# A change to a kernel

A Trainium2 kernel in raw Bass. Each change is traced through the code before it is run; then its result is given, and at the end why.

## The inputs

From the reference program:

~~~python
kernel_name = 'mk_gps_d2_gnn_r8_24d7ae'
~~~

The reference program's inputs, by name, type and shape:

~~~text
x: float32 [1250, 768]
src: int32 [40000]
dst: int32 [40000]
edge_weight: float32 [40000]
L0_gnn_W1: float32 [768, 768]
L0_gnn_a_src1: float32 [8, 96]
L0_gnn_a_dst1: float32 [8, 96]
L0_gnn_b1: float32 [768]
L0_gnn_W2: float32 [768, 768]
L0_gnn_a_src2: float32 [1, 768]
L0_gnn_a_dst2: float32 [1, 768]
L0_gnn_b2: float32 [768]
L0_mix_W_qkv: float32 [2304, 768]
L0_mix_W_proj: float32 [768, 768]
L0_mix_b_proj: float32 [768]
L0_ffn_Wg: float32 [768, 8]
L0_ffn_W1: float32 [8, 768, 384]
L0_ffn_b1: float32 [8, 384]
L0_ffn_W2: float32 [8, 384, 768]
L0_ffn_b2: float32 [8, 768]
L1_gnn_Wd: float32 [768, 24]
L1_gnn_bd: float32 [24]
L1_gnn_Wu: float32 [24, 768]
L1_gnn_bu: float32 [768]
L1_gnn_W1: float32 [768, 256]
L1_gnn_b1: float32 [256]
L1_gnn_W2: float32 [256, 768]
L1_gnn_b2: float32 [768]
L1_mix_w_qkv: float32 [768, 2304]
L1_mix_w_proj: float32 [768, 768]
L1_mix_ln_in_g: float32 [768]
L1_mix_ln_in_b: float32 [768]
L1_mix_ln_out_g: float32 [768]
L1_mix_ln_out_b: float32 [768]
L1_ffn_w1: float32 [256, 768, 16]
L1_ffn_w2: float32 [768, 256, 16]
~~~

## The kernel

This version passes the check below. Parts that the changes do not touch are left out, as marked.

~~~python
from contextlib import ExitStack
import concourse.bass as bass
from concourse import mybir
ALU = mybir.AluOpType
ACT = mybir.ActivationFunctionType
AXX = mybir.AxisListType.X
F32 = mybir.dt.float32
I32 = mybir.dt.int32
BF16 = mybir.dt.bfloat16
FP16 = mybir.dt.float16
STAGE = 99
NODES, D, EDGES = 1250, 768, 40000
P = 128
TILE = 125
NT = NODES // TILE
KT = D // P
HALF = D // 2
HEADS, HC = 8, D // 8
FH, FD = 12, 64
EXP, DF = 8, 384
# ... lines 21 to 23 left out
LN_EPS = 1e-5
SPAN = 0.2
SPLINE_H = 8.0 / 13.0
FAR = -1.0e30
COLS = [(0, 312), (624, 313)]
# ... lines 29 to 32 left out
LAST = NODES_P - WIN
# ... lines 34 to 41 left out
ORDER = (0, 3, 1, 2)
TAU = P
ERING = 3
# ... lines 45 to 50 stand in the diff
def query_at(m):
    return 3 + (m - 5) // 6 if m % 6 == 5 and m < 5 + 6 * (QUERIES - 3) else None
def value_at(m):
    return (m - 58) // 2 if m % 2 == 0 and 58 <= m < 58 + 2 * NT else None
def make_plan():
    packets, pieces, last, place = {}, {}, {}, []
    ring, turn, fill = [[0, 1, 2, 3]], [0], [0] * 4
# ... lines 58 to 61 left out
        packets[key] = len(packets)
# ... lines 63 to 91 left out
    ring[0] = [0, 1, 2]
    token_major("mv", ("mWv", 0), ("mWv", 1))
    packet("mP", slot=3)
    ring[0] = [0, 1]
# ... lines 96 to 114 left out
    ring[0] = [0, 1, 2]
# ... lines 116 to 144 left out
    ring[0] = [0, 1, 2, 3]
# ... lines 146 to 207 left out
def build(nc: bass.Bass, A, out):
    packets, pieces, last, packet_at = make_plan()
    with ExitStack() as ctx:
        def sem(name):
            return ctx.enter_context(nc.semaphore(name))
        R_ACC, R_XT, R_CT, R_AA, R_H, R_WS = 7680, 7500, 7680, 12800, 7760, 7680
        arena = ctx.enter_context(nc.sbuf_tensor("arena", [P, R_ACC + R_XT + R_CT + R_AA + R_H + R_WS], F32))
# ... lines 215 to 220 left out
        ct_r = region(R_ACC + R_XT, R_CT)
        aa_r = region(R_ACC + R_XT + R_CT, R_AA)
        h_r = region(R_ACC + R_XT + R_CT + R_AA, R_H)
        ws_r = region(R_ACC + R_XT + R_CT + R_AA + R_H, R_WS)
        acc = acc_r.rearrange("p (t d) -> p t d", t=NT)[0:TILE]
        xT = xt_r[:, 0:KT * NODES].rearrange("p (k n) -> p k n", k=KT)
        H = h_r[0:TILE, 0:NT * D].rearrange("p (t d) -> p t d", t=NT)
        at = [0]
# ... lines 229 to 232 left out
        ident = cut(128)
# ... lines 234 to 236 left out
        mv = cut(NT * 2)[0:TILE].rearrange("p (t s) -> p t s", t=NT)
        stdv = cut(NT)[0:TILE]
        rstd = cut(NT)[0:TILE]
# ... lines 240 to 260 left out
        def ecut(n):
            eo[0] += n
            assert eo[0] <= R_XT
            return xt_r[:, eo[0] - n:eo[0]]
# ... lines 265 to 268 left out
        w_p = [ecut(ECOLS) for _ in range(3)]
        w_f = ecut(ECOLS)
        w_16 = ecut(ECOLS // 2).bitcast(BF16)
        group = ecut(ECOLS)
        member = ecut(ECOLS)
        offset = ecut(ECOLS)
        viol = ecut(ECOLS)
        spot_of = ecut(ECOLS)
# ... lines 277 to 283 stand in the diff
        grid = ecut(NB)
        raw = ecut(9 * P).rearrange("p (a r e) -> p a r e", a=3, r=3)
# ... lines 286 to 288 left out
        CT = ct_r[0:TILE, 0:6400].bitcast(FP16).rearrange("p (t n) -> p t n", t=NT)
        WA = aa_r[0:TILE, :].rearrange("p (t n) -> p t n", t=NT)
        mK = acc
# ... lines 292 to 330 left out
        def rcut(n):
            ro[0] += n
            assert ro[0] <= R_WS
            return ws_r[:, ro[0] - n:ro[0]]
        wg = rcut(KT * EXP).rearrange("p (k e) -> p k e", k=KT)
        pr, rank, cw, chosen, pref, posf, ptmp = (rcut(NT * EXP)[0:TILE].rearrange("p (t e) -> p t e", t=NT)
                                                  for _ in range(7))
        seen = rcut((NT + 1) * EXP)[0:TILE].rearrange("p (t e) -> p t e", t=NT + 1)
        above, tie = (rcut(EXP * EXP)[0:TILE].rearrange("p (e f) -> p e f", e=EXP) for _ in range(2))
        rsum = rcut(NT)[0:TILE]
        rmax = rcut(NT)[0:TILE]
        csum = rcut(NT)[0:TILE]
# ... lines 343 to 350 stand in the diff
        under = ws_r[:, 7104:7168].rearrange("p (e f) -> p e f", e=EXP)
        rooms = ws_r[:, 7168:7176]
        sizes = ws_r[:, 7176:7176 + FULL]
        taus = ws_r[:, 7186:7186 + NTAU]
        full = rcut(EXP * FULL).rearrange("p (e n) -> p e n", e=EXP)
        ntau = rcut(EXP)
        sums = rcut(EXP * EXP).rearrange("p (e f) -> p e f", e=EXP)
        ends = rcut(EXP)
        begin = rcut(EXP)
        past = ws_r[:, 7214:7214 + NTAU * (EXP + 1)].rearrange("p (t e) -> p t e", t=NTAU)
        isexp = rcut(NTAU * EXP).rearrange("p (t e) -> p t e", t=NTAU)
        btmp = rcut(NTAU * EXP).rearrange("p (t e) -> p t e", t=NTAU)
        b1t = rcut(NTAU * 3).rearrange("p (t f) -> p t f", t=NTAU)
        eidf = rcut(NTAU)
# ... lines 365 to 385 stand in the diff
        w1c = ws_r[:, 4844:4844 + KT * HID].rearrange("p (k n) -> p k n", k=KT)
        wu = ws_r[0:RANK, 6380:6380 + D]
        wuT = ws_r[:, 7150:7150 + KT * (RANK + 1)].rearrange("p (k r) -> p k r", k=KT)
        WF = ws_r[0:RANK + 1, 7300:7300 + HID]
        uT = ct_r[0:RANK + 1, 5100:5100 + NODES]
        G1 = ct_r[0:TILE, 0:NT * HID].rearrange("p (t c) -> p t c", t=NT)
        G2 = ct_r[0:TILE, 5120:5120 + NT * HID].rearrange("p (t c) -> p t c", t=NT)
        agT = ct_r[:, 2560:2560 + 2 * NODES].rearrange("p (k n) -> p k n", k=2)
# ... lines 394 to 427 left out
        def ev(name):
            if name not in events:
                events[name] = sem("ev_" + name)
            return events[name]
# ... lines 432 to 444 left out
            def step(self, ins):
                ins.then_inc(self.semaphore, 1)
                self.n += 1
                return ins
            def settle(self):
                self.engine.wait_ge(self.semaphore, self.n)
# ... lines 451 to 467 left out
        def _(sp):
            def load(dst, src, name):
                sp.dma_start(dst, src, allow_slow_non_contiguous=(name == "cols")).then_inc(ev(name), 16)
# ... lines 471 to 490 left out
            WT = {"mWk": (A["mixT"], D), "mWv": (A["mixT"], 2 * D), "mWq": (A["mixT"], 0), "mWp": (A["projT"], 0),
# ... lines 492 to 495 left out
            def send(key):
# ... lines 497 to 503 left out
                if name in WT:
                    t, lo = WT[name]
                    dst, src = wslot[n % 3].rearrange("p (k n) -> p k n", k=KT), square(t, lo + HALF * key[1])
                elif name == "cW2":
                    dst = wslot[n % 3][:, 0:2 * D].rearrange("p (k n) -> p k n", k=2)
# ... lines 509 to 516 stand in the diff
            sp.dma_start(A["spill_w"][0:120], WA[0:120]).then_inc(ev("spill"), 16)
            sp.dma_start(A["spill_w"][120:TILE], WA[120:TILE]).then_inc(ev("spill"), 16)
            sp.wait_ge(ev("ln_xn"), NT)
            load(w2f, A["L0_gnn_W2"].rearrange("(k p) n -> p k n", p=P), "w2f")
            sp.wait_ge(ev("deg_sum"), 1)
            for w, n in enumerate(("src", "dst")):
                load(a2row[:, w, :], A[f"L0_gnn_a_{n}2"].rearrange("h c -> (h c)").partition_broadcast(P), "w2f")
# ... lines 524 to 544 left out
            sp.wait_ge(ev("E_in"), (HEADS + 1) * NT)
            load(wg, A["L0_ffn_Wg"].rearrange("(k p) e -> p k e", p=P), "wg")
            sp.wait_ge(ev("choice_zero"), 1)
            load(b2m[0:EXP], A["L0_ffn_b2"], "b2m")
            sp.wait_ge(packet_ready, packets["agg2", NT - 1] + 1)
            def expert(t):
                e = sp.value_load(eidi[0:1, t:t + 1], min_val=0, max_val=EXP - 1)
                if t >= ERING:
                    sp.wait_ge(packet_ready, packets["sh", t - ERING, 2] + 1)
                sp.dma_start(w1s[t % ERING], A["L0_ffn_W1"][bass.ds(e, 1)].rearrange("e (k p) n -> p (e k) n", p=P))\
                    .then_inc(ev(f"w1_{t % ERING}"), 16)
                if t >= ERING:
                    sp.wait_ge(packet_ready, packets["so", t - ERING] + 1)
                sp.dma_start(w2s[t % ERING], A["L0_ffn_W2"][bass.ds(e, 1)].rearrange("e (k p) n -> p (e k) n", p=P))\
                    .then_inc(ev(f"w2_{t % ERING}"), 16)
# ... lines 560 to 566 stand in the diff
            sp.wait_ge(ev("scattered"), 16 * 2 * NT)
            dispatched(0)
            dispatched(1)
            expert(1)
            for t in range(2, NTAU):
                dispatched(t)
                expert(t)
            load(wd, A["L1_gnn_Wd"].rearrange("(k p) r -> p k r", p=P), "wd")
            load(wu, A["L1_gnn_Wu"], "wd")
# ... lines 576 to 581 stand in the diff
            send(("cW2",))
            send(("vWk", 0))
            sp.wait_ge(packet_ready, packets["cg", NT - 1] + 1)
            send(("vWk", 1))
            sp.wait_ge(ev("rowb_used"), 4)
            load(rowb[0:TILE], A["L1_gnn_b2"].partition_broadcast(TILE), "rowb")
# ... lines 588 to 598 left out
            for key in order:
                if key[0] == "kW1":
# ... lines 601 to 612 left out
                    if key == ("kW1", 0, 0):
                        sp.wait_ge(packet_ready, packets["T", "x4", NT - 1] + 1)
# ... lines 615 to 629 left out
            for i in range(NT):
                sp.wait_ge(ev("final"), i + 1)
                sp.dma_start(outv[:, i, :], acc[:, i, :]).then_inc(ev("out"), 16)
            sp.wait_ge(ev("out"), 16 * NT)
        @block.gpsimd
        def _(pool):
# ... lines 636 to 645 left out
            own.step(pool.iota(spots, [[1, SPOTS]], base=0, channel_multiplier=0,
                               allow_small_or_imprecise_dtypes=True))
            own.step(pool.iota(within, [[1, TILE]], base=0, channel_multiplier=0,
                               allow_small_or_imprecise_dtypes=True))
            own.step(pool.iota(grid, [[WIN, NB]], base=0, channel_multiplier=0,
                               allow_small_or_imprecise_dtypes=True))
            own.step(pool.iota(centre, [[-2, NCP]], base=15, channel_multiplier=0,
                               allow_small_or_imprecise_dtypes=True))
# ... lines 654 to 660 left out
            pool.sem_inc(ev("counted"), 4)
# ... lines 662 to 668 left out
            def spread(row, src, name):
                pool.dma_start(row, src.partition_broadcast(P)).then_inc(ev(name), 16)
# ... lines 671 to 701 left out
            own.step(pool.iota(rooms, [[ROOM, EXP]], base=0, channel_multiplier=0,
                               allow_small_or_imprecise_dtypes=True))
            own.step(pool.iota(sizes, [[TAU, FULL]], base=0, channel_multiplier=0,
                               allow_small_or_imprecise_dtypes=True))
            own.step(pool.iota(taus, [[1, NTAU]], base=0, channel_multiplier=0,
                               allow_small_or_imprecise_dtypes=True))
            own.step(pool.memset(past[:, :, 0:1], 1.0))
            own.settle()
            own.step(pool.affine_select(out=before, in_=before, compare_op=ALU.is_gt, fill=0.0, base=0,
                                        pattern=[[1, P]], channel_multiplier=-1))
            own.step(pool.affine_select(out=under, in_=under, compare_op=ALU.is_gt, fill=0.0, base=0,
                                        pattern=[[1, EXP], [-1, EXP]], channel_multiplier=0))
            own.settle()
            pool.affine_select(out=upto, in_=upto, compare_op=ALU.is_ge, fill=0.0, base=0,
                               pattern=[[1, EXP], [-1, EXP]], channel_multiplier=0).then_inc(ev("tables"), 1)
            pool.wait_ge(packet_ready, packets["h2", NT - 1] + 1)
# ... lines 718 to 741 stand in the diff
            def take_slot(*key):
                g = packets[key]
# ... lines 744 to 826 left out
            def columns(g, n, rows, terms):
                lo, w = COLS[n]
# ... lines 829 to 891 left out
            token_tile("mv", 0, xT, a, b)
            kv = take_slot("mP")
            for i in range(1, NT):
                token_tile("mv", i, xT, a, b)
# ... lines 896 to 923 left out
            for m in range(HEADS * NT):
# ... lines 925 to 927 left out
                pe.wait_ge(ev("A_in"), m + 1)
# ... lines 929 to 981 left out
            def turn_input(i):
                pe.wait_ge(ev("ln_xf"), i + 1)
# ... lines 984 to 990 stand in the diff
                g = take_slot("logit", i)
                for k in range(KT):
# ... lines 993 to 995 left out
            ones = onesc[0:TILE].broadcast_to([TILE, P])
# ... lines 997 to 1001 left out
            pe.wait_ge(ev("A_in"), HEADS * NT + NT)
# ... lines 1003 to 1041 left out
            def turned(t):
                pe.wait_ge(ev(f"xs_{t % ERING}"), 16 * (t // ERING + 1))
# ... lines 1044 to 1049 left out
            for t in range(NTAU):
                pe.wait_ge(ev(f"w1_{t % ERING}"), 16 * (t // ERING + 1))
# ... lines 1052 to 1060 left out
                pe.wait_ge(ev(f"w2_{t % ERING}"), 16 * (t // ERING + 1))
# ... lines 1062 to 1158 left out
            def spline(f, n):
# ... lines 1160 to 1163 left out
                lo, wd_ = COLS[n]
# ... lines 1165 to 1213 left out
        def _(act):
# ... lines 1215 to 1240 left out
            norms = [0]
            def root():
                norms[0] += 1
                act.wait_ge(ev("var"), norms[0])
                act.activation(stdv, stdv, ACT.Sqrt).then_inc(ev("std"), 1)
            def root_of(i):
                norms[0] += 1
                act.wait_ge(ev("var"), norms[0])
                act.activation(stdv[:, i:i + 1], stdv[:, i:i + 1], ACT.Sqrt).then_inc(ev("std"), 1)
            def turned_tile(s, i, dst):
                g = take(act, "T", s, i)
                leave(g, dst[:, :, i * TILE:i * TILE + TILE].rearrange("p (b k) n -> p b k n", b=2),
                      banks(g, 375).rearrange("p b (k n) -> p b k n", k=3))
# ... lines 1254 to 1261 left out
            act.wait_ge(ev("xs_zero"), 16)
# ... lines 1263 to 1268 left out
                    turned_tile("xn", 0, xT)
                if i + 1 < NT:
                    turned_tile("xn", i + 1, xT)
# ... lines 1272 to 1302 left out
            def exponentials(m):
# ... lines 1304 to 1312 left out
                if m >= 2:
                    act.wait_ge(ev("A_in"), m - 1)
                d = drow[h % 2]
                own.step(act.activation(AT[m % AHEAD], d[0][0:TILE], ACT.Exp, bias=alS[:, i, h:h + 1]))
                act.activation(e2[m % 2], d[1][0:TILE], ACT.Exp, bias=alS2[:, i, h:h + 1]).then_inc(ev("E_in"), 1)
# ... lines 1318 to 1345 left out
            def exponentials2(i):
                first, second = drow2[0][0:TILE], drow2[1][0:TILE]
# ... lines 1348 to 1352 left out
                if i < NT - 1:
                    own.step(act.activation(AT2[i], first, ACT.Exp, bias=alS[:, i, 0:1]))
                    act.activation(buf, second, ACT.Exp, bias=alS2[:, i, 0:1]).then_inc(ev("E_in"), 1)
                else:
                    own.step(act.activation(buf, second, ACT.Exp, bias=alS2[:, i, 0:1]))
                    own.settle()
                    act.activation(AT2[i], first, ACT.Exp, bias=alS[:, i, 0:1]).then_inc(ev("E_in"), 1)
# ... lines 1360 to 1369 left out
            def gate(i):
# ... lines 1371 to 1374 left out
                act.activation(pr[:, i, :], pr[:, i, :], ACT.Exp, accum_out=rsum[:, i:i + 1]).then_inc(ev("pexp"), 1)
# ... lines 1376 to 1389 left out
            act.wait_ge(ev("b1t"), 1)
            for t in range(NTAU):
                for f in range(3):
                    g = take(act, "sh", t, f)
                    leave(g, hTt[t % 2][:, f, :], slot(g)[:, 0:TAU], ACT.Relu, bias=b1t[:, t, f:f + 1])
                if t + 1 < NTAU:
                    turned(t + 1)
            def low_rank(n):
                g = take(act, "ad", n)
# ... lines 1399 to 1417 stand in the diff
                g = take(act, "T", s, i)
                for k in range(KT):
                    o = slot(g)[:, 512 * (k // 3) + TILE * (k % 3):512 * (k // 3) + TILE * (k % 3) + TILE]
                    ins = act.activation(dst[:, k, i * TILE:i * TILE + TILE], o, ACT.Identity,
                                         bias=gb_c[:, w + 1, k:k + 1], scale=gb_c[:, w, k:k + 1])
# ... lines 1423 to 1428 left out
            for f in range(2):
                for n in range(2):
                    g = take(act, "cb", f, n)
                    lo, w = COLS[n]
                    leave(g, agT[:, f, lo:lo + 2 * w].rearrange("p (b n) -> p b n", b=2), banks(g, w))
            def squared(g, norm, i):
# ... lines 1435 to 1454 left out
            def query_norm(i):
                g = take(act, "vq", i)
                act.wait_ge(ev("q_norm"), i)
                squared(g, rq, i).then_inc(ev("q_norm"), 1)
# ... lines 1459 to 1468 left out
            for i in range(NT):
# ... lines 1470 to 1472 left out
                    turned_tile("x4", i - 2, xT)
# ... lines 1474 to 1476 left out
                if i == NT - 2:
# ... lines 1478 to 1481 left out
                    act.activation(knq[0][:, FIRST], kv_[0][:, FIRST], ACT.Square).then_inc(ev("squares_h"), 1)
            turned_tile("x4", NT - 2, xT)
            turned_tile("x4", NT - 1, xT)
            emptied(act, "T", "x4", NT - 1)
            for q in range(KT * 4):
# ... lines 1487 to 1494 left out
                act.activation(knq[e][:, s], kv_[e][:, s], ACT.Square).then_inc(ev("squares"), 1)
            def from_spline(n):
                g = take(act, "s1", 0, n)
                lo, w = COLS[n]
# ... lines 1499 to 1504 left out
            for i in range(NT):
# ... lines 1506 to 1512 left out
                for r in range(4):
                    own.step(act.activation(ts[:, 250 * r:250 * r + 250].rearrange("p (c n) -> p c n", c=2),
                                            h1T[:, :, i * TILE:i * TILE + TILE], ACT.Identity,
                                            bias=centre[:, 6 + r:7 + r], scale=1.0 / SPLINE_H))
# ... lines 1517 to 1523 left out
                act.activation(tb, tv, ACT.Relu, bias=onesc, scale=-1.0).then_inc(ev("dist2"), 1)
# ... lines 1525 to 1529 left out
                act.activation(tnq, tv, ACT.Square).then_inc(ev("squares2"), 1)
        @block.vector
        def _(dve):
            own = Tally(dve, dve_step)
            def chain(ins):
                own.step(ins)
                own.settle()
# ... lines 1537 to 1568 left out
            dve.tensor_reduce(flagf[:, 0:1], viol[:, 0:ET], AXX, ALU.add).then_inc(ev("viol"), 1)
# ... lines 1570 to 1591 left out
            def spotted(par, spot):
                for u in range(SPREAD):
                    dve.tensor_scalar(oh_spot[:, par, u, :], spots, spot(u), None, ALU.is_equal).then_inc(ev("hot"), 1)
            def add_block(s, b):
                at = dve.value_load(basei[0:1, bass.ds(b, 1)], min_val=0, max_val=LAST)
                c = bass.ds(at, WIN)
                v = ps[0:TILE, s, :].rearrange("p (k n) -> p k n", k=2)[:, :, 0:SPOTS].rearrange("p k (j w) -> p k j w", j=NT)
                dve.wait_ge(ev("counted"), b + 4)
                dve.tensor_tensor(CT[:, :, c], v[:, 0], CT[:, :, c], ALU.add).then_inc(ev("counted"), 1)
# ... lines 1601 to 1617 left out
            norms = [0]
            def statistics(i, src):
                for c in range(2):
                    own.step(dve.bn_stats(st[:, i, c, :], src[:, i, c * HALF:c * HALF + HALF]))
                own.settle()
                chain(dve.bn_aggr(mv[:, i, :], st[:, i].rearrange("p c s -> p (c s)")))
                dve.tensor_scalar(stdv[:, i:i + 1], mv[:, i, 1:2], LN_EPS, None, ALU.add).then_inc(ev("var"), 1)
                norms[0] += 1
                return norms[0]
            dve.wait_ge(ev("cleared"), 1)
            steps = own.n
            with dve.If(flag == 0):
# ... lines 1630 to 1643 left out
                counted = [statistics(0, acc), statistics(1, acc)]
# ... lines 1645 to 1647 left out
            with dve.Else():
                dve.wait_ge(ev("x"), 32)
                counted = [statistics(0, acc), statistics(1, acc)]
# ... lines 1651 to 1660 left out
            dve.wait_ge(ev("counted"), NB + 4)
            dve.wait_ge(ev("added"), NB + 4)
            dve.memset(flagf[0:1, 2:3], 0.0).then_inc(ev("adj_all"), 1)
            def layer_norm(s, src, dst, free=None):
# ... lines 1665 to 1671 left out
                dve.tensor_scalar(stdv, mv[:, :, 1], LN_EPS, None, ALU.add).then_inc(ev("var"), 1)
                norms[0] += 1
                dve.wait_ge(ev("std"), norms[0])
                chain(dve.reciprocal(rstd, stdv))
                if free:
                    dve.wait_ge(*free)
                for i in range(NT):
                    dve.tensor_scalar(dst[:, i, :], src[:, i, :], mv[:, i, 0:1], rstd[:, i:i + 1],
                                      ALU.subtract, ALU.mult).then_inc(ev("ln_" + s), 1)
# ... lines 1681 to 1687 stand in the diff
            def add_packet(i, *key, scalar=1.0):
                g = take(dve, *key)
                give(dve.scalar_tensor_tensor(out=two(acc[:, i, :]), in0=banks(g, HALF)[0:TILE], scalar=scalar,
                                              in1=two(acc[:, i, :]), op0=ALU.mult, op1=ALU.add), g)
# ... lines 1692 to 1695 left out
            def add_bias_row():
                bias_row()
                dve.tensor_tensor(acc, acc, rowb[0:TILE].unsqueeze(1).broadcast_to([TILE, NT, D]), ALU.add)\
                   .then_inc(ev("rowb_used"), 1)
                dve.wait_ge(ev("rowb_used"), rowbs[0])
# ... lines 1701 to 1707 stand in the diff
                dve.wait_ge(ev("exp_in"), exps[0])
                chain(dve.tensor_scalar(e, e, 1.0, None, ALU.min))
                w = e.shape[-1] // 2
                give(dve.scalar_tensor_tensor(out=two(dst), in0=banks(g, w)[0:e.shape[0]], scalar=0.0, in1=two(e),
                                              op0=ALU.max, op1=ALU.add), g)
            def logits(i):
                for w in range(2):
                    own.step(dve.tensor_tensor(prod[:, w, :].rearrange("p (h c) -> p h c", h=HEADS), H97[:, i, :, 0:HC],
# ... lines 1716 to 1736 left out
            def weigh(m):
# ... lines 1738 to 1740 left out
                dve.scalar_tensor_tensor(out=a, in0=a, scalar=1.0, in1=CT[:, m % NT, 0:NODES],
                                         op0=ALU.min, op1=ALU.mult).then_inc(ev("A_in"), 1)
            dve.wait_ge(ev("arow"), 32)
            for i in range(NT):
# ... lines 1745 to 1748 left out
                if 1 <= i < 5:
                    if i == 1:
                        dve.wait_ge(ev("spill"), 32)
                    lo, n = ((5, 5), (3, 2), (2, 1), (1, 1))[i - 1]
# ... lines 1753 to 1762 left out
            for j in range(NT):
                for q in range(3):
                    g = take(dve, "neg", j, q)
                    n = 4 if q < 2 else 2
                    src = slot(g)[0:TILE, 0:252].bitcast(FP16).rearrange("p (i n) -> p i n", i=4)[:, 0:n, 0:TILE]
                    dst = negA[:, j, 500 * q:500 * q + TILE * n].rearrange("p (i n) -> p i n", i=n)
                    give(dve.tensor_scalar(dst, src, 0.0, FAR, ALU.is_equal, ALU.mult), g)
            gone(dve, "neg", NT - 1, 2)
            dve.tensor_copy(rz, stdv).then_inc(ev("neg_done"), 1)
# ... lines 1772 to 1785 left out
            def segments(n):
# ... lines 1787 to 1790 left out
                if j == NT - 1:
                    dve.tensor_copy(rz, stdv).then_inc(ev("smx"), 1)
# ... lines 1793 to 1807 left out
            def query(u):
                p, n = u // 2, u % 2
                lo, w = COLS[n]
# ... lines 1811 to 1831 left out
            dve.tensor_copy(rz, stdv).then_inc(ev("P_in"), 1)
# ... lines 1833 to 1844 left out
            def value(i):
# ... lines 1846 to 1859 left out
                dve.tensor_copy(rk, stdv).then_inc(ev("ln_y"), 1)
# ... lines 1861 to 1892 left out
            for i in range(NT):
# ... lines 1894 to 1896 left out
                if i == NT - 3:
                    dve.tensor_copy(rz, stdv).then_inc(ev("rowb_used"), 1)
# ... lines 1899 to 1919 left out
            for i in range(NT):
                dve.wait_ge(ev("E_in"), HEADS * NT + i + 1)
# ... lines 1922 to 1924 left out
                dve.scalar_tensor_tensor(out=a, in0=a, scalar=1.0, in1=CT[:, i, 0:NODES],
                                         op0=ALU.min, op1=ALU.mult).then_inc(ev("A_in"), 1)
            add_bias_row()
            def gate(i):
# ... lines 1929 to 1942 left out
                dve.tensor_scalar(chosen[:, i, :], rank[:, i, :], 1.5, None, ALU.is_lt).then_inc(ev("chosen"), 1)
# ... lines 1944 to 1951 left out
            def slots(i):
                g = take(dve, "prefix", i)
                give(dve.tensor_copy(pref[:, i, :], slot(g)[0:TILE, 0:EXP]), g)
                emptied(dve, "prefix", i)
                chain(dve.tensor_tensor(posf[:, i, :], pref[:, i, :], rooms[0:TILE], ALU.add))
                for k in range(2):
# ... lines 1958 to 1963 stand in the diff
            for j in range(NT):
                if j >= 2:
# ... lines 1966 to 1973 left out
                own.step(dve.scalar_tensor_tensor(out=acc[:, j, 0:385], in0=slot(g)[0:TILE, 0:385],
                                                  scalar=rz[:, j:j + 1], in1=acc[:, j, 0:385],
                                                  op0=ALU.mult, op1=ALU.add))
                give(dve.scalar_tensor_tensor(out=acc[:, j, 385:D], in0=slot(g)[0:TILE, 512:512 + 383],
                                              scalar=rz[:, j:j + 1], in1=acc[:, j, 385:D],
# ... lines 1979 to 1985 stand in the diff
            g = take(dve, "counts")
            give(dve.tensor_tensor(full, slot(g)[:, 0:EXP].unsqueeze(2).broadcast_to([P, EXP, FULL]),
                                   sizes.unsqueeze(1).broadcast_to([P, EXP, FULL]), ALU.is_gt), g)
            emptied(dve, "counts")
            chain(dve.tensor_reduce(ntau, full, AXX, ALU.add))
            chain(dve.tensor_tensor(sums, ntau.unsqueeze(1).broadcast_to([P, EXP, EXP]), upto, ALU.mult))
            chain(dve.tensor_reduce(ends, sums, AXX, ALU.add))
            chain(dve.tensor_tensor(begin, ends, ntau, ALU.subtract))
            chain(dve.tensor_tensor(past[:, :, 1:EXP + 1], ends.unsqueeze(1).broadcast_to([P, NTAU, EXP]),
                                    taus.unsqueeze(2).broadcast_to([P, NTAU, EXP]), ALU.is_le))
            chain(dve.tensor_reduce(eidf, past[:, :, 1:EXP + 1], AXX, ALU.add))
            chain(dve.tensor_scalar(eidf, eidf, EXP - 1.0, None, ALU.min))
            dve.tensor_copy(eidi, eidf).then_inc(ev("map"), 1)
            chain(dve.tensor_tensor(isexp, past[:, :, 0:EXP], past[:, :, 1:EXP + 1], ALU.subtract))
# ... lines 2000 to 2008 stand in the diff
                give(dve.tensor_tensor(two(acc[:, i, :]), banks(g, HALF)[0:TILE], two(acc[:, i, :]), ALU.add), g)
            dve.wait_ge(ev("cols"), 16 * 7)
# ... lines 2011 to 2039 stand in the diff
            own.settle()
            emptied(dve, "wuT")
# ... lines 2042 to 2057 stand in the diff
            dve.tensor_scalar(stdv, hs, LN_EPS, None, ALU.add).then_inc(ev("var"), 1)
            norms[0] += 1
            dve.wait_ge(ev("std"), norms[0])
            chain(dve.reciprocal(hs, stdv))
            for i in range(NT):
                take(dve, "T", "x3", i)
                dve.tensor_scalar(H[:, i, :], H[:, i, :], hs[:, i:i + 1], None, ALU.mult).then_inc(ev("ln_hin"), 1)
# ... lines 2065 to 2097 left out
            for i in range(NT):
                g = take(dve, "vq", i)
                dve.wait_ge(ev("q_norm"), i + 1)
                give(dve.tensor_tensor(two(H[:, i, :]), banks(g, HALF)[0:TILE], two(kvrow), ALU.mult), g)
                emptied(dve, "vq", i)
                for c in range(2):
                    own.step(dve.bn_stats(st[:, i, c, :], H[:, i, c * HALF:c * HALF + HALF]))
                own.step(dve.tensor_scalar(rq[:, i:i + 1], rq[:, i:i + 1], 1e-24, LN_EPS, ALU.max, ALU.mult))
                own.settle()
# ... lines 2107 to 2113 stand in the diff
                before = {0: 5, 1: 7, 2: 5, 3: 7}[f % 4]
                if f - before >= 0:
                    dve.wait_ge(ev("s1_mm"), f - before + 1)
# ... lines 2117 to 2133 left out
            def middle(q, s, done):
                f, x, of = 4 * q, xT[:, q // 4, s], knq[q % 2][:, s]
# ... lines 2136 to 2139 left out
                masked(feat[place(f + 2)][:, s], x, (q % 4 - 1.5) * SPLINE_H, ALU.is_lt, inner).then_inc(ev(done), 1)
                dve.wait_ge(ev(done), f + 3)
                masked(inner, x, (q % 4 - 1.5) * SPLINE_H, ALU.is_ge, inner).then_inc(ev(done), 1)
# ... lines 2143 to 2149 stand in the diff
                    pulse(0, FIRST, "squares_h")
                    outer(0, FIRST, "basis_h")
                if i == NT - 1:
                    middle(0, FIRST, "basis_h")
            take(dve, "T", "x4", NT - 1)
            emptied(dve, "T", "x4", NT - 1)
# ... lines 2156 to 2163 left out
            def from_spline(n):
                g = take(dve, "s1", 1, n)
                lo, w = COLS[n]
# ... lines 2167 to 2222 left out
~~~

## The check

Each version is built for the chip and then run in the instruction-level simulator with its race detector on. The run must end, and the outputs must be finite and agree with the reference within bounds. A version can fail by a data race, a semaphore race, a deadlock, NaN or inf, wrong values, a read of memory that it has not written, or a refusal by the build. The simulator fills memory that was never written with NaN and refuses most reads of bytes that still belong to an earlier tile. The race detector takes semaphore waits and drains, with what follows from them, as order. Queue order serves between TensorE's matmuls and transposes, except in the row-tile case below; on another engine it does not order a compute instruction's write after an earlier compute instruction's read, whatever the distance. It also counts as data races, when nothing orders them, two engines on one PSUM bank and 32-partition quadrant, reads included; two matmuls from different row tiles of one tiling mode into one bank and quadrant; and two Pool instructions in which different Q7 cores both read or both write the same 16 partitions, the cores being counted from each operand's start partition. A wait on an engine's compute instruction covers its earlier compute instructions. Most reads of SBUF or PSUM bytes last written under another tensor's name are refused, padding included.

## Change 1, to the kernel above

~~~diff
--- before.py
+++ after.py
@@ -45,6 +45,7 @@
 NTAU = (2 * NODES + EXP * (TAU - 1)) // TAU
 FULL = -(-NODES // TAU)
 ROOM = FULL * TAU
+ROW = 768 + 2
 AHEAD = 4
 QUERIES = 2 * KT
 SHIFTED = 3
@@ -277,7 +278,7 @@
         spot8 = ecut(2 * SPREAD).rearrange("p (b t) -> p b t", b=2)
         out8 = ecut(SPREAD)
         off8 = ecut(SPREAD)
-        zero16 = ecut(256).bitcast(BF16)
+        zero16 = ecut(ROW // 2).bitcast(BF16)
         base = ecut(NB + 1)
         shift = ecut(NB)
         basei = ecut(NB).bitcast(I32)
@@ -343,8 +344,12 @@
         csum0 = rcut(1)
         slotf = rcut(2 * NT)[0:TILE].rearrange("p (k t) -> p k t", k=2)
         sloti = rcut(2 * NT)[0:TILE].bitcast(I32).rearrange("p (k t) -> p k t", k=2)
-        yslotf = rcut(2 * NT)[0:TILE].rearrange("p (k t) -> p k t", k=2)
-        ysloti = rcut(2 * NT)[0:TILE].bitcast(I32).rearrange("p (k t) -> p k t", k=2)
+        total = rcut(NT)[0:TILE]
+        ssq = rcut(NT)[0:TILE]
+        nmu = rcut(NT)[0:TILE]
+        ptab = rcut(1)
+        spare = rcut(NTAU)
+        home = rcut(2)
         share = rcut(2 * NT)[0:TILE].rearrange("p (k t) -> p k t", k=2)
         before = ws_r[:, 6912:7040]
         upto = ws_r[:, 7040:7104].rearrange("p (e f) -> p e f", e=EXP)
@@ -365,21 +370,25 @@
         eidi = rcut(NTAU).bitcast(I32)
         rowf = rcut(NTAU)
         rowi = rcut(NTAU).bitcast(I32)
+        rowp = rcut(NTAU)
+        desti = rcut(NTAU).bitcast(I32)
         cwT = rcut(NODES)
         b2m = rcut(D)
         assert ro[0] <= 4700
-        xf = ct_r[0:TILE, 0:NT * D].rearrange("p (t d) -> p t d", t=NT)
+        X0 = R_ACC + R_XT + R_CT - NT * ROW
+        xf_all = arena[0:TILE, X0:X0 + NT * ROW].rearrange("p (t d) -> p t d", t=NT)
+        xf = [xf_all[:, NT - 1 - t, :] for t in range(NT)]
         xfT = [aa_r[:, 750 * n:750 * n + 750].rearrange("p (k n) -> p k n", k=KT) for n in range(2)]
         w1s = [r[:, 0:2304].rearrange("p (k n) -> p k n", k=KT) for r in (aa_r[:, 0:4608], aa_r[:, 4608:9216], h_r)]
         w2s = [r[:, 2304:4608].rearrange("p (k n) -> p k n", k=3) for r in (aa_r[:, 0:4608], aa_r[:, 4608:9216], h_r)]
-        xs2 = [aa_r[:, 9216 + D * n:9984 + D * n] for n in range(ERING)]
+        xs2 = [aa_r[:, 9216 + ROW * n:9216 + ROW * n + ROW] for n in range(ERING)]
         xsT = [ct_r[:, D * n:D * n + D].rearrange("p (k n) -> p k n", k=KT) for n in range(2)]
         hTt = [ct_r[:, 1536 + HALF * n:1920 + HALF * n].rearrange("p (f n) -> p f n", f=3) for n in range(2)]
         yb = [ct_r[:, 4608 + D * n:4608 + D * n + D] for n in range(3)]
         back = [[H[:, t, :] for t in range(NT)],
                 [aa_r[0:TILE, D * t:D * t + D] for t in range(NT)]]
-        xs_d = nc.dram_tensor("xs_rows", (EXP * ROOM, D), F32).ap()
-        y_d = nc.dram_tensor("y_rows", (NTAU * TAU, D), F32).ap()
+        xs_d = nc.dram_tensor("xs_rows", (EXP * ROOM + TAU, ROW), F32).ap()
+        z_d = nc.dram_tensor("z_rows", (1 + 2 * NODES + NTAU * TAU, D), F32).ap()
         nmean = rcut(NT)[0:TILE]
         assert ro[0] <= 4700
         wd = ws_r[:, 4700:4700 + KT * RANK].rearrange("p (k r) -> p k r", k=KT)
@@ -509,8 +518,8 @@
                     src = A["L1_gnn_W2"].rearrange("(k p) n -> p k n", p=P)
                 sp.dma_start(dst, src).then_inc(piece_in[n % 3], 16)
             sp.wait_ge(ev("consts"), 1)
-            load(xs_d.rearrange("(p q) (c n) -> p (q c) n", p=P, c=3),
-                 zero16.bitcast(F32).unsqueeze(1).broadcast_to([P, 3 * EXP * ROOM // P, 256]), "xs_zero")
+            load(xs_d.rearrange("(p q) (c n) -> p (q c) n", p=P, c=2),
+                 zero16.bitcast(F32).unsqueeze(1).broadcast_to([P, 2 * (EXP * ROOM + TAU) // P, ROW // 2]), "xs_zero")
             for key in order[0:3]:
                 send(key)
             sp.wait_ge(ev("adj_all"), 1)
@@ -560,7 +569,8 @@
             def dispatched(t):
                 if t >= ERING:
                     sp.wait_ge(packet_ready, packets["sT", t - ERING] + 1)
-                r = sp.value_load(rowi[0:1, t:t + 1], min_val=0, max_val=EXP * ROOM - TAU)
+                    sp.wait_ge(ev("dest"), t - ERING + 1)
+                r = sp.value_load(rowi[0:1, t:t + 1], min_val=0, max_val=EXP * ROOM)
                 sp.dma_start(xs2[t % ERING], xs_d[bass.ds(r, TAU)]).then_inc(ev(f"xs_{t % ERING}"), 16)
             sp.wait_ge(ev("map"), 2)
             expert(0)
@@ -576,6 +586,12 @@
             load(w1c, A["L1_gnn_W1"].rearrange("(k p) n -> p k n", p=P), "wd")
             sp.wait_ge(ev("rowb_used"), 3)
             load(rowb[0:TILE, 0:HID], A["L1_gnn_b1"].partition_broadcast(TILE), "rowb")
+            for q in range(3):
+                sp.wait_ge(ev(f"y_out{q}"), 16 * len(range(q, NTAU, 3)))
+            for t in range(NT):
+                for k in range(2):
+                    lo = 1 + k * NODES + t * TILE
+                    sp.dma_start(back[k][t], z_d[lo:lo + TILE]).then_inc(ev(f"back{t}"), 16)
             sp.wait_ge(ev("ln_x3"), NT)
             load(WA[0:120], A["spill_w"][0:120], "wa_back")
             load(WA[120:TILE], A["spill_w"][120:TILE], "wa_back")
@@ -718,24 +734,27 @@
             pool.wait_ge(ev("E_in"), (HEADS + 1) * NT)
             own.step(pool.memset(cwT, 0.0))
             own.step(pool.memset(b2m, 0.0))
+            pool.wait_ge(ev("A_in"), (HEADS + 1) * NT)
+            own.step(pool.iota(ptab, [[0, 1]], base=0, channel_multiplier=1,
+                               allow_small_or_imprecise_dtypes=True))
+            own.step(pool.iota(spare, [[TAU, NTAU]], base=1 + NODES, channel_multiplier=1,
+                               allow_small_or_imprecise_dtypes=True))
+            own.step(pool.iota(xf_all[:, :, D], [[-TILE, NT]], base=1 + (NT - 1) * TILE, channel_multiplier=1,
+                               allow_small_or_imprecise_dtypes=True))
             own.settle()
             pool.memset(csum0, 0.0).then_inc(ev("choice_zero"), 1)
             for t in range(NT):
                 pool.wait_ge(ev("slots"), t + 1)
                 for k in range(2):
                     pool.indirect_dma_start(out=xs_d, out_offset=bass.IndirectOffsetOnAxis(ap=sloti[:, k, t:t + 1], axis=0),
-                                            in_=xf[:, t, :], in_offset=None).then_inc(ev("scattered"), 16)
+                                            in_=xf[t], in_offset=None).then_inc(ev("scattered"), 16)
             for n in range(NTAU):
                 emptied(pool, "so", n)
-                pool.dma_start(y_d[n * P:n * P + P], yb[n % 3]).then_inc(ev(f"y_out{n % 3}"), 16)
+                pool.wait_ge(ev("dest"), n + 1)
+                pool.indirect_dma_start(out=z_d, out_offset=bass.IndirectOffsetOnAxis(ap=desti[:, n:n + 1], axis=0),
+                                        in_=yb[n % 3], in_offset=None).then_inc(ev(f"y_out{n % 3}"), 16)
             for q in range(3):
                 pool.wait_ge(ev(f"y_out{q}"), 16 * len(range(q, NTAU, 3)))
-            pool.wait_ge(ev("b1t"), 1)
-            for t in range(NT):
-                for k in range(2):
-                    pool.indirect_dma_start(out=back[k][t], out_offset=None, in_=y_d,
-                                            in_offset=bass.IndirectOffsetOnAxis(ap=ysloti[:, k, t:t + 1], axis=0))\
-                        .then_inc(ev(f"back{t}"), 16)
             pool.memset(uT, 1.0).then_inc(ev("u_ones"), 1)
         @block.tensor
         def _(pe):
@@ -984,7 +1003,7 @@
                 g = take_slot("T", "xf", i)
                 for k in range(KT):
                     o = slot(g)[:, 512 * (k // 3) + TILE * (k % 3):512 * (k // 3) + TILE * (k % 3) + TILE]
-                    mm = pe.transpose(o, xf[:, i, k * P:k * P + P], ident[0:TILE, 0:TILE])
+                    mm = pe.transpose(o, xf[i][:, k * P:k * P + P], ident[0:TILE, 0:TILE])
                 ready(mm)
             def logit(i):
                 emptied(pe, "T", "xf", i)
@@ -1399,19 +1418,23 @@
                 lo, w = COLS[n]
                 leave(g, uT[0:RANK, lo:lo + 2 * w].rearrange("p (b n) -> p b n", b=2), banks(g, w)[0:RANK],
                       ACT.Relu, bias=bd_c[0:RANK])
+            def squares(i):
+                act.wait_ge(ev("centred"), i + 1)
+                act.activation(H[:, i, :], acc[:, i, :], ACT.Square, bias=nmu[:, i:i + 1], accum_out=ssq[:, i:i + 1])\
+                   .then_inc(ev("squared"), 1)
             def normalised(i):
-                root_of(i)
                 act.wait_ge(ev("shifted"), i + 1)
                 act.activation(H[:, i, :], acc[:, i, :], ACT.Identity, bias=nmean[:, i:i + 1], scale=rstd[:, i:i + 1])\
                    .then_inc(ev("ln_x3"), 1)
-            normalised(0)
-            for i in range(NT):
-                if i + 1 < NT:
-                    normalised(i + 1)
-                turned_tile("x3", i, xT)
-                if i == 6:
-                    act.wait_ge(ev("u_ones"), 1)
-                    low_rank(0)
+            for i in range(NT):
+                squares(i)
+                root_of(i)
+                if i >= 1:
+                    turned_tile("x3", i - 1, xT)
+                normalised(i)
+            turned_tile("x3", NT - 1, xT)
+            act.wait_ge(ev("u_ones"), 1)
+            low_rank(0)
             low_rank(1)
             act.wait_ge(ev("cols"), 16 * 7)
             def turned_affine(s, i, dst, w):
@@ -1681,7 +1704,7 @@
             def normal(s, i, n, src, dst):
                 dve.wait_ge(ev("std"), n)
                 chain(dve.reciprocal(rstd[:, i:i + 1], stdv[:, i:i + 1]))
-                dve.tensor_scalar(dst[:, i, :], src[:, i, :], mv[:, i, 0:1], rstd[:, i:i + 1],
+                dve.tensor_scalar(dst, src[:, i, :], mv[:, i, 0:1], rstd[:, i:i + 1],
                                   ALU.subtract, ALU.mult).then_inc(ev("ln_" + s), 1)
             def two(a):
                 return a.rearrange("p (b n) -> p b n", b=2)
@@ -1701,7 +1724,7 @@
             for i in range(NT):
                 if 1 <= i and i + 1 < NT:
                     counted.append(statistics(i + 1, acc))
-                normal("xn", i, counted[i], acc, H)
+                normal("xn", i, counted[i], acc, H[:, i, :])
             exps = [0]
             def feature_map(g, e, dst):
                 exps[0] += 1
@@ -1958,6 +1981,7 @@
                     chain(dve.scalar_tensor_tensor(out=ptmp[:, i, :], in0=rank[:, i, :], scalar=float(k),
                                                    in1=posf[:, i, :], op0=ALU.is_equal, op1=ALU.mult))
                     chain(dve.tensor_reduce(slotf[:, k, i:i + 1], ptmp[:, i, :], AXX, ALU.add))
+                chain(dve.tensor_copy(xf[i][:, D + 1:D + 2], slotf[:, 0, i:i + 1]))
                 dve.tensor_copy(sloti[:, :, i:i + 1], slotf[:, :, i:i + 1]).then_inc(ev("slots"), 1)
             dve.wait_ge(ev("tables"), 1)
             chain(dve.memset(seen[:, 0, :], 0.0))
@@ -1979,7 +2003,7 @@
                                               op0=ALU.mult, op1=ALU.add), g)
                 own.settle()
                 emptied(dve, "agg2", j)
-                normal("xf", j, statistics(j, acc), acc, xf)
+                normal("xf", j, statistics(j, acc), acc, xf[j][:, 0:D])
             slots(NT - 2)
             gate(NT - 1)
             slots(NT - 1)
@@ -2000,9 +2024,11 @@
             chain(dve.tensor_tensor(btmp, isexp, begin.unsqueeze(1).broadcast_to([P, NTAU, EXP]), ALU.mult))
             chain(dve.tensor_reduce(rowf, btmp, AXX, ALU.add))
             chain(dve.tensor_tensor(rowf, taus, rowf, ALU.subtract))
-            chain(dve.tensor_scalar(rowf, rowf, FULL - 1.0, float(TAU), ALU.min, ALU.mult))
+            chain(dve.tensor_scalar(rowf, rowf, float(FULL), float(TAU), ALU.min, ALU.mult))
             chain(dve.scalar_tensor_tensor(out=rowf, in0=eidf, scalar=float(ROOM), in1=rowf, op0=ALU.mult, op1=ALU.add))
             dve.tensor_copy(rowi, rowf).then_inc(ev("map"), 1)
+            dve.wait_ge(ev("choice_zero"), 1)
+            chain(dve.tensor_scalar(rowp, rowf, ptab[:, 0:1], None, ALU.add))
             weigh_choice(NT - 1)
             for i in range(NT):
                 g = take(dve, "bo", i)
@@ -2011,29 +2037,37 @@
             for f in range(3):
                 chain(dve.tensor_tensor(btmp, isexp, eb1[:, :, f].unsqueeze(1).broadcast_to([P, NTAU, EXP]), ALU.mult))
                 chain(dve.tensor_reduce(b1t[:, :, f], btmp, AXX, ALU.add))
-            chain(dve.scalar_tensor_tensor(out=posf, in0=begin[0:TILE].unsqueeze(1).broadcast_to([TILE, NT, EXP]),
-                                           scalar=float(TAU), in1=pref, op0=ALU.mult, op1=ALU.add))
-            for k in range(2):
-                chain(dve.scalar_tensor_tensor(out=ptmp, in0=rank, scalar=float(k), in1=posf, op0=ALU.is_equal,
-                                               op1=ALU.mult))
-                chain(dve.tensor_reduce(yslotf[:, k, :], ptmp, AXX, ALU.add))
-            chain(dve.tensor_copy(ysloti, yslotf))
             dve.tensor_copy(rz, dinv).then_inc(ev("b1t"), 1)
             dve.wait_ge(ev("cw_in"), NT)
             for k in range(2):
                 chain(dve.scalar_tensor_tensor(out=ptmp, in0=rank, scalar=float(k), in1=cw, op0=ALU.is_equal,
                                                op1=ALU.mult))
                 chain(dve.tensor_reduce(share[:, k, :], ptmp, AXX, ALU.add))
+            def destination(n):
+                dve.wait_ge(ev(f"xs_{n % ERING}"), 16 * (n // ERING + 1))
+                token, first = xs2[n % ERING][:, D:D + 1], xs2[n % ERING][:, D + 1:D + 2]
+                own.step(dve.tensor_scalar(home[:, 0:1], first, rowp[:, n:n + 1], float(NODES), ALU.not_equal, ALU.mult))
+                chain(dve.tensor_scalar(home[:, 1:2], token, 0.0, spare[:, n:n + 1], ALU.is_equal, ALU.mult))
+                chain(dve.scalar_tensor_tensor(out=home[:, 0:1], in0=home[:, 0:1], scalar=home[:, 1:2], in1=token,
+                                               op0=ALU.add, op1=ALU.add))
+                dve.tensor_copy(desti[:, n:n + 1], home[:, 0:1]).then_inc(ev("dest"), 1)
+                dve.wait_ge(ev("dest"), n + 1)
             for n in range(NTAU):
+                destination(n)
                 g = take(dve, "so", n)
                 if n >= 3:
                     dve.wait_ge(ev(f"y_out{n % 3}"), 16 * (n // 3))
                 give(dve.tensor_copy(two(yb[n % 3]), banks(g, HALF)), g)
-            def lowered(i, n):
-                dve.wait_ge(ev("std"), n)
+            def varied(i):
+                dve.wait_ge(ev("squared"), i + 1)
+                dve.tensor_scalar(stdv[:, i:i + 1], ssq[:, i:i + 1], 1.0 / D, LN_EPS, ALU.mult, ALU.add)\
+                   .then_inc(ev("var"), 1)
+                norms[0] += 1
+            def lowered(i):
+                dve.wait_ge(ev("std"), norms[0])
                 chain(dve.reciprocal(rstd[:, i:i + 1], stdv[:, i:i + 1]))
-                dve.scalar_tensor_tensor(out=nmean[:, i:i + 1], in0=mv[:, i, 0:1], scalar=-1.0, in1=rstd[:, i:i + 1],
-                                         op0=ALU.mult, op1=ALU.mult).then_inc(ev("shifted"), 1)
+                dve.tensor_tensor(nmean[:, i:i + 1], nmu[:, i:i + 1], rstd[:, i:i + 1], ALU.mult)\
+                   .then_inc(ev("shifted"), 1)
             g = take(dve, "wuT")
             own.step(dve.tensor_copy(wuT[:, :, RANK:RANK + 1], bu_c.unsqueeze(2)))
             give(dve.tensor_copy(wuT[:, :, 0:RANK], slot(g)[:, 0:KT * RANK].rearrange("p (k r) -> p k r", k=KT)), g)
@@ -2042,16 +2076,22 @@
             dve.tensor_copy(rz, dinv).then_inc(ev("wu_turned"), 1)
             g = take(dve, "F")
             give(dve.tensor_copy(WF, slot(g)[0:RANK + 1, 0:HID]), g)
-            counted = []
             for t in range(NT):
                 dve.wait_ge(ev(f"back{t}"), 32)
-                for k in range(2):
-                    chain(dve.scalar_tensor_tensor(out=acc[:, t, :], in0=back[k][t], scalar=share[:, k, t:t + 1],
-                                                   in1=acc[:, t, :], op0=ALU.mult, op1=ALU.add))
-                counted.append(statistics(t, acc))
+                own.step(dve.scalar_tensor_tensor(out=acc[:, t, :], in0=back[0][t], scalar=share[:, 0, t:t + 1],
+                                                  in1=acc[:, t, :], op0=ALU.mult, op1=ALU.add))
                 if t >= 1:
-                    lowered(t - 1, counted[t - 1])
-            lowered(NT - 1, counted[NT - 1])
+                    varied(t - 1)
+                own.settle()
+                chain(dve.scalar_tensor_tensor(out=acc[:, t, :], in0=back[1][t], scalar=share[:, 1, t:t + 1],
+                                               in1=acc[:, t, :], op0=ALU.mult, op1=ALU.add, accum_out=total[:, t:t + 1]))
+                if t >= 1:
+                    lowered(t - 1)
+                dve.tensor_scalar(nmu[:, t:t + 1], total[:, t:t + 1], -1.0 / D, None, ALU.mult).then_inc(ev("centred"), 1)
+                dve.wait_ge(ev("centred"), t + 1)
+            varied(NT - 1)
+            chain(dve.tensor_scalar(mv[:, :, 1], ssq, 1.0 / D, None, ALU.mult))
+            lowered(NT - 1)
             hs = rq
             chain(dve.tensor_tensor(hs, rstd, rstd, ALU.mult))
             chain(dve.tensor_tensor(hs, hs, mv[:, :, 1], ALU.mult))
@@ -2107,7 +2147,7 @@
                 chain(dve.bn_aggr(mv[:, i, :], st[:, i].rearrange("p c s -> p (c s)")))
                 dve.tensor_tensor(stdv[:, i:i + 1], mv[:, i, 1:2], rq[:, i:i + 1], ALU.add).then_inc(ev("var"), 1)
                 norms[0] += 1
-                normal("at", i, norms[0], H, H)
+                normal("at", i, norms[0], H, H[:, i, :])
             def masked(out_, in_, edge, op, of):
                 return dve.scalar_tensor_tensor(out=out_, in0=in_, scalar=edge, in1=of, op0=op, op1=ALU.mult)
             def vacant(f):
@@ -2143,7 +2183,7 @@
             for i in range(NT):
                 add_packet(i, "vo", i)
                 emptied(dve, "vo", i)
-                normal("x4", i, statistics(i, acc), acc, H)
+                normal("x4", i, statistics(i, acc), acc, H[:, i, :])
                 if i == NT - 3:
                     fold(0, FIRST, "dist_h", "pieces_h")
                 if i == NT - 2:
~~~

### Trace

1. Hunks in order.
 - `ROW` is 770.
 - `zero16` grows from 256 to 385 words.
 - `yslotf`/`ysloti` leave; `total`, `ssq`, `nmu`, `ptab`, `spare`, `home`, `rowp`, `desti` arrive.
 - `xf` becomes ten reversed 770-wide rows at `X0`; `xs2` widens; `xs_d` is (10368, 770); `z_d` replaces `y_d`.
 - The zero load is reshaped, and `dispatched` waits on `dest` with bound 10240.
 - `back` loads move to SP.
 - Pool gains an `A_in` wait and three iotas, and scatters `yb` through `desti`.
 - PE indexes `xf[i]`.
 - ACT gains `squares`, and `low_rank(0)` moves behind all x3 turns.
 - DVE: `normal` takes a tile; there are a slot tag, a row clamp at `FULL`, `rowp`, `destination`, `varied`, `lowered` and a new x3 loop.

2. Sizes. NTAU = 3516 // 128 = 27, FULL = 10, ROOM = 1280. Zero load: 10368 / 128 = 81 rows of two 385-word runs, so both sides are [128, 162, 385]. Each of 16 engines gets 8·162 = 1296 data descriptors, far below 65,535. Who fills `zero16`, and its other uses, are left out.

3. The `rcut` space. Printed cuts now: 48+560+88+128+30+1+40+30+30+20 = 975. Then 80+8+64+8+8+216+216+81+27 gives 1683, five 27s give 1818, and `cwT`, `b2m`, `nmean` give 3846. That is under 4700 words if `ro` starts near 0; its start is left out. Net growth is 74 words. The `ecut` growth is 129 words and its total cannot be formed.

4. Does the new `xf` trample live data? X0 = 22860 − 7700 = 15160, and `ct_r` starts at 15180. So `xf[9]` (index 0) takes the last 20 words of `xt_r`, and `xf[0]` sits at the top of `ct_r`. `xf[9]` is written last, after DVE has taken ("agg2", 9). Later x3 writes into `xT` follow all scatters. What occupies those 20 words and `ct_r` above 6400 during agg2 is left out.

5. The Pool iota of column D lands at `ct_r` word 770j+748, inside CT's 6400 words for small j. DVE reads CT in the tensor op that increments `A_in`, up to 90. `pool.wait_ge(ev("A_in"), (HEADS + 1) * NT)` waits for 90, which covers that read. Values: base 1126 − 125j + p, with j = 9−t, gives 1+125t+p, the token plus one. DVE's normal writes only columns 0:768, so the tag survives.

6. Column 769: `chain(dve.tensor_copy(xf[i][:, D + 1:D + 2], ...))` settles before the `slots` increment, and Pool waits on `slots` before scattering. PE transposes read only columns below 768.

7. Tile rows. Expert e, τ−begin from 0 to 9: row 1280e + 128(τ−begin). An unused τ is at least 20 (2500/128 is above 19), has `isexp` all zero and `eidf` 7, so min(τ,10)·128 + 8960 = 10240. This fits `max_val=EXP * ROOM` and reads 10240 to 10367, the zeroed spare block, inside 10368 rows.

8. Destinations. A rank-0 copy has first == rowp, so it goes to row tok+1. A rank-1 copy differs, so 1250 is added: 1251 to 2500. A zero row: token 0, home0 = 1250, spare = 1251+p+128n, sum 2501+p+128n, with maximum 5956 in a `z_d` of 5957 rows. Could first = 0 equal rowp = 0 on an empty row? Only if expert 0's slot 0 is empty, and then expert 0 has no tile. Indices are unique, and each row 1..2500 is written once; `back` reads 1+1250k+125t, exactly those.

9. `destination` on DVE. `ptab` and `spare` come from Pool; DVE waits `choice_zero`, which follows Pool's settle. The first two ops write separate `home` columns and the chain settles both. The integer copy is followed by `dve.wait_ge(ev("dest"), n + 1)`, so the next trip's write of `home` is ordered. Every operand is SBUF starting at partition 0, with fp32 pointer scalars or immediates; no quadrant mix arises.

10. Ring trips. n=0: xs_0 at 16. t=3: SP waits sT 0 and `dest` 1, then refills `xs2[0]`. n=26: xs_2 at 144. The next increment on one `xs_` semaphore comes only after `dest`, which follows DVE's wait, so no wait can be met by the wrong DMA. Circular? `dest` n needs xs n and, before it, so n−1; expert n−1 needs only tiles n−4 and the earlier dispatches. `dest` 0 follows bo and `b1t`, which sh 0 already needed. No cycle among printed waits.

11. `yb` reuse: DVE waits `y_out{n % 3}` at 16·(n//3), and Pool scatters after emptied so n and `dest` n+1. SP loads `back` after all `y_out`. That implies every so matmul has finished, so `h_r` and `aa_r` weights are dead. The Trainium skill's DMA page says only the full increment means landed data; SP waits for full multiples. The dropped Pool `b1t` wait served `ysloti`, which is gone. The `rowb_used` 3 wait stands ahead of the loads; one `add_bias_row` is printed before the gates, and the earlier increments are partly left out.

12. The x3 loop. t=0: first add settled, second add with `total`, then `nmu` raises `centred` to 1. ACT squares(0) writes H[0] after DVE's read of it has settled, then waits `var`. t=1: `varied(0)` waits `squared` 1, `lowered(0)` waits `std`, and `shifted` is 1; ACT normalised(0) writes H[0] again. That second ACT write is ordered through squared, var and the ACT wait. Last: `varied(9)`, `mv` variance, `lowered(9)`. Counts of `var` and `std` match one per tile. Scale: −total/768 as bias and ssq/768+eps give the former mean and variance; `mv[:, :, 1]` lacks eps, as before. `accum_out` is taken as the row sum.

13. Could ACT's new order lock PSUM slots? ACT turns x3 tiles 7, 8, 9 before low_rank(0). If ad 0 is planned after T x3 6, the next three packets are T 7, 8, 9. With `ring[0] = [0, 1, 2, 3]`, the last ring printed, these use the other three slots, and ad 1 reuses ad 0's slot once ACT drains it. A ring of three would lock, but no later change of ring is printed; the exact plan lines are left out. ACT's turned_tile(i−1) needs only ln_x3 i, already raised.

14. `xs2` reaches aa word 11526 of 12800, loaded after all scatters. `uT` memset follows all `y_out`, and the `wa_back` load follows ln_x3 10, after DVE's reads of `back[1]`.

15. Weighing. No printed line yields a fault. Residual doubts are `zero16`'s hidden uses, tenants of `ct_r`'s top, and slot order for ad 0. The riskiest new access is the refill of `xs2`, closed by `sp.wait_ge(ev("dest"), t - ERING + 1)`. The forecast is a pass, with a slot deadlock the likeliest failure.

Verdict before the run: it passes the check (chance of passing: 75 in 100).

### Result

The version passed the check. It also gave the right result on a Trainium2 chip.

## Why change 1 passed

A near version failed with a data race:

~~~text
RaceCondition: Single-core race (core 0)
WRITE(z_rows) without proper synchronization with prior op WRITE(z_rows) that updates ev_y_out0 to 32, but this WRITE only waited on ev_y_out0 >= 16. Both are SDMA packets (numbered per (queue, engine) ring, over the whole run, in the order their producers registered them): prior is packet #56 on SWDGE queue 0 (qPoolDynamic) engine 12; current is packet #58 on SWDGE queue 0 (qPoolDynamic) engine 12: same ring (engine 12), but no packet from #56 up to (not including) #58 carries DMB or WB, and a bit on the later packet itself orders nothing before it. Remedy: DMB or WB on the earlier packet (or [cut]
[cut]
~~~

From that version to this one (the hunks that bear on the fault; one other is left out):

~~~diff
--- before.py
+++ after.py
@@ -348,5 +348,6 @@
         ssq = rcut(NT)[0:TILE]
         nmu = rcut(NT)[0:TILE]
-        ptab = rcut(2)
+        ptab = rcut(1)
+        spare = rcut(NTAU)
         home = rcut(2)
         share = rcut(2 * NT)[0:TILE].rearrange("p (k t) -> p k t", k=2)
@@ -388,5 +389,5 @@
                 [aa_r[0:TILE, D * t:D * t + D] for t in range(NT)]]
         xs_d = nc.dram_tensor("xs_rows", (EXP * ROOM + TAU, ROW), F32).ap()
-        z_d = nc.dram_tensor("z_rows", (1 + 3 * NODES + TAU, D), F32).ap()
+        z_d = nc.dram_tensor("z_rows", (1 + 2 * NODES + NTAU * TAU, D), F32).ap()
         nmean = rcut(NT)[0:TILE]
         assert ro[0] <= 4700
@@ -735,5 +736,7 @@
             own.step(pool.memset(b2m, 0.0))
             pool.wait_ge(ev("A_in"), (HEADS + 1) * NT)
-            own.step(pool.iota(ptab, [[2 * NODES + 1, 2]], base=0, channel_multiplier=1,
+            own.step(pool.iota(ptab, [[0, 1]], base=0, channel_multiplier=1,
+                               allow_small_or_imprecise_dtypes=True))
+            own.step(pool.iota(spare, [[TAU, NTAU]], base=1 + NODES, channel_multiplier=1,
                                allow_small_or_imprecise_dtypes=True))
             own.step(pool.iota(xf_all[:, :, D], [[-TILE, NT]], base=1 + (NT - 1) * TILE, channel_multiplier=1,
@@ -2045,5 +2048,5 @@
                 token, first = xs2[n % ERING][:, D:D + 1], xs2[n % ERING][:, D + 1:D + 2]
                 own.step(dve.tensor_scalar(home[:, 0:1], first, rowp[:, n:n + 1], float(NODES), ALU.not_equal, ALU.mult))
-                chain(dve.tensor_scalar(home[:, 1:2], token, 0.0, ptab[:, 1:2], ALU.is_equal, ALU.mult))
+                chain(dve.tensor_scalar(home[:, 1:2], token, 0.0, spare[:, n:n + 1], ALU.is_equal, ALU.mult))
                 chain(dve.scalar_tensor_tensor(out=home[:, 0:1], in0=home[:, 0:1], scalar=home[:, 1:2], in1=token,
                                                op0=ALU.add, op1=ALU.add))
~~~

The easiest place to break is the scatter of `yb` into `z_rows`. Up to three of these DMAs, one per `yb` buffer, can be in flight, so their destination rows must be disjoint. Real copies are: rank 0 goes to 1..1250 and rank 1 to 1251..2500, each once. Empty rows need rows of their own for every tile in flight. `spare[:, n:n + 1]`, from the iota `[[TAU, NTAU]]` with `base=1 + NODES`, gives 1251+p+128n; with the 1250 from `not_equal`, the row is 2501+p+128n. That is at most 5956 in a tensor of 5957 rows, and no two tiles share one.

The near version used `ptab[:, 1:2]` = 2501+p for every tile, so empty rows went to 3751+p whatever n was. Two tiles with an empty row at the same p wrote the same `z_rows` row. Its message says this: a WRITE of `z_rows` against a prior WRITE that raises `ev_y_out0` to 32, with only 16 waited for. The prior is thus the second scatter on that semaphore, likely n = 3, since n = 0 raises it to 16; the later one is likely n = 4 or 5. Same-ring order did not count. The rule comes from the message, and the DMA page agrees that two DMAs on one engine are unordered.

The trace in hindsight. The forecast was right. Step 8 decided it: it derived 2501+p+128n, the maximum 5956 in 5957 rows, and unique indices, though it did not say that overlapping scatters in flight are what makes uniqueness across tiles necessary. Step 15 named the refill of `xs2` as riskiest; the near version's race lay in the scatter instead. Steps 2, 3, 4, 11 and 13 leaned partly on left-out lines: other uses of `zero16`, the start of `ro`, tenants of `ct_r`, early `rowb_used` increments and the packet plan. The pass settles those doubts for the simulator: the build found space, and neither a race nor a slot deadlock appeared.

To carry over. When a plain store becomes an indirect scatter with several DMAs in flight, compute the destination rows of padding entries too, and check that they differ between DMAs as well as within one, unless a completion wait separates them.
